# Expert FFN matmuls recast as three float32r passes, with split weights and activations and a new SBUF layout for the expert phase

A Trainium2 kernel in raw Bass, reviewed for correctness before it was run.

## The reference

~~~python
import numpy as np
import jax
import jax.numpy as jnp
def _softmax(x, axis=-1):
    return jax.nn.softmax(x, axis=axis)
def _gelu(x):
    return jax.nn.gelu(x, approximate=True)
def _silu(x):
    return jax.nn.silu(x)
def _sigmoid(x):
    return jax.nn.sigmoid(x)
def _layernorm(x, axis=-1, eps=1e-05):
    m = jnp.mean(x, axis=axis, keepdims=True)
    v = jnp.var(x, axis=axis, keepdims=True)
    return (x - m) / jnp.sqrt(v + eps)
def _scatter_add(tgt, idx, src, axis=0):
    return tgt.at[idx].add(src)
def _segment_sum(src, seg, n):
    return jax.ops.segment_sum(src, seg, n)
kernel_name = 'mk_gnn_ffn_d1_gnn_r8_1e1fb0'
def setup_inputs(seed: int=0):
    np.random.seed(seed)
    _w = jnp.asarray
    def _rec_inputs():
        import jax
        import jax.numpy as jnp
        _gk = jax.random.key(seed)
        x = -0.0002117 + 1 * jax.random.normal(jax.random.fold_in(_gk, 1), (12500, 256), jnp.float32)
        src = jax.random.randint(jax.random.fold_in(_gk, 2), (200000,), 0, 12500, jnp.int32)
        dst = jnp.minimum((12500 * jax.random.uniform(jax.random.fold_in(_gk, 3), (200000,)) ** 2.0).astype(jnp.int32), 99999)
        _o = jnp.argsort(dst, stable=True)
        src = src[_o]
        dst = dst[_o]
        edge_weight = jax.random.uniform(jax.random.fold_in(_gk, 12), (200000,), jnp.float32, 0.0, 1)
        return (x, src, dst, edge_weight)
    x, src, dst, edge_weight = _rec_inputs()
    def _L0_gnn_setup():
        import jax, jax.numpy as jnp
        import numpy as np
        N = 12500
        E = 200000
        D_IN = 256
        D_OUT = 256
        key = jax.random.key(seed)
        ks = jax.random.split(key, 8)
        stdv1 = 1.0 / np.sqrt(D_IN)
        stdv2 = 1.0 / np.sqrt(D_OUT)
        return {'x': jax.random.normal(ks[0], (N, D_IN), dtype=jnp.float32), 'edge_val': jax.random.uniform(ks[1], (E,), dtype=jnp.float32), 'W1': jax.random.uniform(ks[2], (D_OUT, D_IN), minval=-stdv1, maxval=stdv1, dtype=jnp.float32), 'b1': jax.random.uniform(ks[3], (D_OUT,), minval=-stdv1, maxval=stdv1, dtype=jnp.float32), 'W2': jax.random.uniform(ks[4], (D_OUT, D_OUT), minval=-stdv2, maxval=stdv2, dtype=jnp.float32), 'b2': jax.random.uniform(ks[5], (D_OUT,), minval=-stdv2, maxval=stdv2, dtype=jnp.float32), 'eps': jnp.zeros((1,), dtype=jnp.float32), 'edge_src': jax.random.randint(ks[6], (E,), 0, N, dtype=jnp.int32), 'edge_dst': jax.random.randint(ks[7], (E,), 0, N, dtype=jnp.int32)}
    _L0_gnn_all = _L0_gnn_setup()
    _L0_gnn_in = {k: v for k, v in _L0_gnn_all.items() if k in ('W1', 'b1', 'W2', 'b2', 'eps')}
    del _L0_gnn_all
    def _L0_ffn_setup():
        import jax, jax.numpy as jnp
        import numpy as np
        B, S, D, E, H, K = (4, 512, 256, 8, 512, 2)
        key = jax.random.key(seed)
        ks = jax.random.split(key, 6)
        x = jax.random.normal(ks[0], (B, S, D), jnp.float32)
        Wg = jax.random.normal(ks[1], (D, E), jnp.float32) * 0.02
        bg = jnp.zeros((E,), jnp.float32)
        W1 = jax.random.normal(ks[2], (E, D, H), jnp.float32) * 0.02
        b1 = jnp.zeros((E, H), jnp.float32)
        W2 = jax.random.normal(ks[3], (E, H, D), jnp.float32) * 0.02
        b2 = jnp.zeros((E, D), jnp.float32)
        return {'x': x, 'Wg': Wg, 'bg': bg, 'W1': W1, 'b1': b1, 'W2': W2, 'b2': b2}
    _L0_ffn_all = _L0_ffn_setup()
    _L0_ffn_in = {k: v for k, v in _L0_ffn_all.items() if k in ('Wg', 'bg', 'W1', 'b1', 'W2', 'b2')}
    del _L0_ffn_all
    return {'x': x, 'src': src, 'dst': dst, 'edge_weight': edge_weight, 'L0_gnn_W1': _L0_gnn_in['W1'], 'L0_gnn_b1': _L0_gnn_in['b1'], 'L0_gnn_W2': _L0_gnn_in['W2'], 'L0_gnn_b2': _L0_gnn_in['b2'], 'L0_gnn_eps': _L0_gnn_in['eps'], 'L0_ffn_Wg': _L0_ffn_in['Wg'], 'L0_ffn_bg': _L0_ffn_in['bg'], 'L0_ffn_W1': _L0_ffn_in['W1'], 'L0_ffn_b1': _L0_ffn_in['b1'], 'L0_ffn_W2': _L0_ffn_in['W2'], 'L0_ffn_b2': _L0_ffn_in['b2']}
def reference(x, src, dst, edge_weight, L0_gnn_W1, L0_gnn_b1, L0_gnn_W2, L0_gnn_b2, L0_gnn_eps, L0_ffn_Wg, L0_ffn_bg, L0_ffn_W1, L0_ffn_b1, L0_ffn_W2, L0_ffn_b2):
    import jax
    import jax.numpy as jnp
    def _L0_gnn_ref(x, edge_val, W1, b1, W2, b2, eps, edge_src, edge_dst):
        import jax, jax.numpy as jnp
        import numpy as np
        N = 12500
        E = 200000
        D_IN = 256
        D_OUT = 256
        msgs = edge_val[:, None] * x[edge_src]
        agg = jax.ops.segment_sum(msgs, edge_dst, num_segments=N)
        support = (1.0 + eps) * x + agg
        h = jax.nn.relu(support @ W1.T + b1)
        return h @ W2.T + b2
    def _L0_ffn_ref(x, Wg, bg, W1, b1, W2, b2):
        import jax, jax.numpy as jnp
        import numpy as np
        B, S, D, E, H, K = (4, 512, 256, 8, 512, 2)
        Bv, Sv, Dv = x.shape
        gate_scores = x @ Wg + bg
        _, idx = jax.lax.top_k(gate_scores, K)
        mask = jax.nn.one_hot(idx, E, dtype=x.dtype).sum(axis=-2)
        xf = x.reshape(-1, Dv)
        mf = mask.reshape(-1, E)
        h = jax.nn.gelu(jnp.einsum('td,edh->teh', xf, W1) + b1[None], approximate=False)
        y = jnp.einsum('teh,ehd->ted', h, W2) + b2[None]
        out = jnp.einsum('ted,te->td', y, mf)
        return out.reshape(Bv, Sv, Dv)
    x = x + _L0_gnn_ref(_layernorm(x, axis=-1), edge_weight, L0_gnn_W1, L0_gnn_b1, L0_gnn_W2, L0_gnn_b2, L0_gnn_eps, src, dst)
    x = x + _L0_ffn_ref(_layernorm(x, axis=-1)[None], L0_ffn_Wg, L0_ffn_bg, L0_ffn_W1, L0_ffn_b1, L0_ffn_W2, L0_ffn_b2)[0]
    return x
_drawn_inputs = setup_inputs
def setup_inputs(seed=0):
    import zlib
    import numpy as np
    out = dict(_drawn_inputs(seed))
    spreads = {'L0_ffn_bg': (0.0, 0.1), 'L0_ffn_b1': (0.0, 0.1), 'L0_ffn_b2': (0.0, 0.1)}
    factors = {'L0_gnn_b1': 2.868}
    for name, (base, spread) in spreads.items():
        noise = np.random.default_rng([zlib.crc32(name.encode()), seed]).standard_normal(out[name].shape)
        drawn = base * np.exp(spread * noise) if base else spread * noise
        out[name] = jnp.asarray(drawn.astype(out[name].dtype))
    for name, factor in factors.items():
        out[name] = (out[name] * factor).astype(out[name].dtype)
    return out
~~~

## The kernel before

This version passed the check below.

Parts that the change does not touch are left out, as marked.

~~~python
from contextlib import ExitStack
import concourse.bass as bass
from concourse import mybir
ALU = mybir.AluOpType
ACT = mybir.ActivationFunctionType
AX = mybir.AxisListType
F32 = mybir.dt.float32
BF16 = mybir.dt.bfloat16
I32 = mybir.dt.int32
U32 = mybir.dt.uint32
P = 128
N = 12500
E = 200000
D = 256
H = 512
NE = 8
NT = 98
LAST = N - 97 * P
NW = NT * P
EPS = 1e-05
CH = 1563
KG = 4
NG = 391
CHP = NG * KG
WIN = 128
BMAX = N - WIN
NBK = 25
RS = 12800
TT = 256
NTI = 105
DUMMY = 8
XROWS = NE * RS + DUMMY * TT
RING = 24
SR = 8
DX = 260
XB = 3
NB = 6
TB = 4
YB = 3
ITEMS = []
for _g in range(NG):
    ITEMS.append(("g", _g))
    if _g % 8 == 7 and _g // 8 < NBK:
        ITEMS.append(("o", _g // 8))
IB = 4
def rows_of(t):
    return LAST if t == NT - 1 else P
def tiles_of(k):
    return list(range(4 * k, min(4 * k + 4, NT)))
def units(k):
    if k == NBK - 1:
        return [(P, NT - 2, 1), (LAST, NT - 1, 1)]
    return [(P, 4 * k, 2), (P, 4 * k + 2, 2)]
def width_of(k):
    return min(512, N - 512 * k)
def gnn_moe(nc, x, src, dst, ew, gW1, gb1, gW2, gb2, geps, Wg, bg, fW1, fb1, fW2, fb2, out):
    st = nc.dram_tensor("norms", (P, NT * 2), F32, kind="Internal").ap()
    xs = nc.dram_tensor("expert_rows", (XROWS, DX), F32, kind="Internal").ap()
    with ExitStack() as ctx:
        def sb(name, shape, dt=F32):
            return ctx.enter_context(nc.sbuf_tensor(name, shape, dt))
        def sem(name):
            return ctx.enter_context(nc.semaphore(name))
        sup = sb("sup", [P, 2, NW])
        ident = sb("ident", [P, P])
        iotai = sb("iotai", [P, P], I32)
        iotaf = sb("iotaf", [P, P])
        pcol = sb("pcol", [P, 1])
        ltri = sb("ltri", [P, P], BF16)
        onesb = sb("onesb", [P, P], BF16)
        onesr = sb("onesr", [1, P])
        idente = sb("idente", [P, P])
        zrow = sb("zrow", [P, DX])
        ids = sb("ids", [P, 4 * 25], I32)
        W1T = sb("W1T", [P, 2, D])
        W2T = sb("W2T", [P, 2, D])
        b1c = sb("b1c", [P, 2])
        b2b = sb("b2b", [P, D])
        epsc = sb("epsc", [P, 2])
        Wgs = sb("Wgs", [P, 2, NE])
        bgb = sb("bgb", [P, NE])
        slots = sb("slots", [P, 4 * 25, 2], I32)
        hT = sb("hT", [P, 2, 2, 512])
        xb = sb("xb", [P, XB, 4, D])
        AW = 16640
        arena = sb("arena", [P, AW])
        used = [0]
        def region(words, parts=P):
            a = used[0]
            used[0] = a + words + (-words) % 8
            assert used[0] <= AW, used[0]
            return arena[0:parts, a:a + words]
        srcT = region(CHP).bitcast(I32)
        wT = region(CHP)
        rel = region(CHP)
        basei = region(NG + 1, 1)[:, 0:NG].bitcast(I32)
        dsti, ju = (xb.rearrange("p b s d -> p (b s d)")[:, 0:CHP] for _ in range(2))
        dsti = dsti.bitcast(I32)
        jv = hT.rearrange("p b m n -> p (b m n)")[:, 0:CHP]
        gring = region(RING * D).rearrange("p (r d) -> p r d", r=RING)
# ... lines 101 to 109 left out
        gbad = region(NG + 1)[:, 0:NG // 2 + 1].bitcast(BF16)[:, 0:NG]
        gflag = region(NG + 1, 1)[:, 0:NG].bitcast(I32)
        flagf = region(8, 1)
        flagi = region(8, 1)[:, 0:1].bitcast(I32)
        col = region(8)
        used[0] = 0
        x2n = region(NB * 4 * DX).rearrange("p (b s d) -> p b s d", b=NB, s=4)
        x2T = region(2 * 4 * P).rearrange("p (b s k n) -> p b s k n", b=2, s=2, k=2)
        lg, mx8, ix8 = (region(4 * NBK * NE).rearrange("p (t e) -> p t e", e=NE) for _ in range(3))
        ix8 = ix8.bitcast(U32)
        ixf = region(4 * NBK * 2).rearrange("p (t e) -> p t e", e=2)
        oh = region(2 * 4 * NBK * NE).rearrange("p (j t e) -> p j t e", j=2, e=NE)
        cmp = region(2 * NTI * NE, 1).rearrange("p (a t e) -> p a t e", a=2, e=NE)
        used[0] = 0
        w1c = region(2 * 2 * H).rearrange("p (b k h) -> p b k h", b=2, k=2)
        b2t = region(NE * D).rearrange("p (e d) -> p e d", e=NE)
        b1t = region(NE * 4).rearrange("p (e j) -> p e j", e=NE)
        xt = region(TB * 2 * DX).rearrange("p (b s d) -> p b s d", b=TB, s=2)
        xtT = region(2 * 2 * TT).rearrange("p (b k n) -> p b k n", b=2, k=2)
        gT = region(2 * 4 * TT).rearrange("p (b j n) -> p b j n", b=2, j=4)
        yt = region(YB * 2 * D).rearrange("p (b s d) -> p b s d", b=YB, s=2)
        w1t = sup[:, 0, 0:NE * 2 * H].rearrange("p (e k h) -> p e k h", e=NE, k=2)
        w2t = sup[:, 1, 0:NE * 4 * D].rearrange("p (e j d) -> p e j d", e=NE, j=4)
        bst = sb("bst", [P, 4 * 25, 6])
        mv = sb("mv", [P, 4 * 25, 2])
        rsd = sb("rsd", [P, 4 * 25, 2])
        am = sb("am", [P, 4 * 25, NE], BF16)
        asum = sb("asum", [P, NBK + 1, NE], BF16)
        ared = sb("ared", [P, NE])
        eoff = sb("eoff", [P, NE])
        rk = sb("rk", [P, 4, NE])
        rt = sb("rt", [P, 2, 4, NE])
        slf = sb("slf", [P, 2, 4])
        cnt = sb("cnt", [P, NE])
        zf = sb("zf", [P, 2, NE])
        zi = sb("zi", [P, 2, NE], I32)
        tei = sb("tei", [1, 2, NE], I32)
        tef = sb("tef", [1, NE])
        cum = sb("cum", [1, 2, NE])
        tab = sb("tab", [1, 5, NTI + 7])
        tabi = sb("tabi", [1, 2, NTI + 7], I32)
        ps = ctx.enter_context(nc.psum_tensor("ps", [P, 8, 512], F32))
        s_cst = sem("s_cst")
        s_src = sem("s_src")
        s_ef = sem("s_ef")
        s_w = sem("s_w")
        s_fl = sem("s_fl")
        s_rel = sem("s_rel")
        s_bi = sem("s_bi")
        s_bp = sem("s_bp")
        s_z = sem("s_z")
        s_xl = [sem(f"s_xl{i}") for i in range(2)]
        s_v1 = sem("s_v1")
# ... lines 163 to 189 left out
        s_lg = sem("s_lg")
        s_am = sem("s_am")
        s_k = sem("s_k")
        s_kr = sem("s_kr")
        s_sl = sem("s_sl")
        s_sc = [sem(f"s_sc{i}") for i in range(NB)]
        s_cn = sem("s_cn")
        s_tb = sem("s_tb")
        s_zs = sem("s_zs")
        s_wl = sem("s_wl")
        s_tl = [sem(f"s_tl{i}") for i in range(TB)]
        s_wc = sem("s_wc")
        s_tt = sem("s_tt")
        s_te = sem("s_te")
        s_ht = sem("s_ht")
        s_gt = sem("s_gt")
        s_yt = sem("s_yt")
        s_ye = sem("s_ye")
        s_ac = [sem(f"s_ac{i}") for i in range(2)]
        def slot_counts(slots, each):
            now, to = [0] * slots, []
            for k in range(NBK):
                now[k % slots] += each(k)
                to.append(now[k % slots])
            return to, now
        def parts(k):
            return 16 * (1 + (NT - 1 in tiles_of(k)))
        SCB, SCN = slot_counts(NB, lambda k: 32 * len(tiles_of(k)))
        XBB, XBN = slot_counts(XB, parts)
        def experts_of(engine, i, names):
            if i % 7 == 0:
                names.extend(nc.values_load_multi_w_load_instructions(
# ... lines 222 to 235 left out
        def _(sp):
            sp.dma_start(srcT, src).then_inc(s_src, 16)
            sp.dma_start(dsti, dst).then_inc(s_ef, 16)
            sp.dma_start(wT, ew).then_inc(s_ef, 16)
            for k in range(NBK):
                b = k % 2
                if k >= 2:
                    sp.wait_ge(s_po, k - 1)
                r0 = 512 * k
                n = len([t for t in tiles_of(k) if t != NT - 1])
                sp.dma_start(xin[:, b, 0:n, :], x[r0:r0 + n * P, :].rearrange("(t p) d -> p t d", p=P)).then_inc(s_xl[b], 16)
                if NT - 1 in tiles_of(k):
                    sp.dma_start(xin[0:LAST, b, n, :], x[97 * P:N, :]).then_inc(s_xl[b], 16)
            sp.wait_ge(s_n1, ITEMS.index(("o", NBK - 1)) + 1)
            sp.dma_start(st, own.rearrange("p t a -> p (t a)")).then_inc(s_st, 16)
            sp.wait_ge(s_rel, 1)
            def xload(k):
                b = k % XB
                if k >= XB:
                    sp.wait_ge(s_xo[b], XBB[k - XB])
                    sp.wait_ge(s_n2, min(4 * (k - XB) + 4, NT))
                full = [t for t in tiles_of(k) if t != NT - 1]
                sp.dma_start(xb[:, b, 0:len(full), :],
                             x[512 * k:512 * k + P * len(full), :].rearrange("(t p) d -> p t d", p=P)).then_inc(s_xb[b], 16)
                if NT - 1 in tiles_of(k):
                    sp.dma_start(xb[0:LAST, b, len(full), :], x[97 * P:N, :]).then_inc(s_xb[b], 16)
            for k in range(XB):
                xload(k)
            for k in range(NBK):
                b = k % XB
                sp.wait_ge(s_x2, 2 * k + 2)
                full = [t for t in tiles_of(k) if t != NT - 1]
                sp.dma_start(out[512 * k:512 * k + P * len(full), :].rearrange("(t p) d -> p t d", p=P),
                             xb[:, b, 0:len(full), :]).then_inc(s_xo[b], 16)
                if NT - 1 in tiles_of(k):
                    sp.dma_start(out[97 * P:N, :], xb[0:LAST, b, len(full), :]).then_inc(s_xo[b], 16)
                if k + XB < NBK:
                    xload(k + XB)
                if k % 2 == 1 and k // 2 < NE:
                    e = k // 2
                    sp.wait_ge(s_h, 2 * k + 2)
                    sp.dma_start(w1t[:, e, :, :], fW1[e, :, :].rearrange("(k p) h -> p k h", p=P)).then_inc(s_wl, 16)
                    sp.dma_start(w2t[:, e, :, :], fW2[e, :, :].rearrange("(j p) d -> p j d", p=P)).then_inc(s_wl, 16)
            for b in range(NB):
                sp.wait_ge(s_sc[b], SCN[b])
            sp.wait_ge(s_tb, 1)
            ends = nc.values_load_multi_w_load_instructions(
                zi[0:1, 0, :], engines=[mybir.EngineType.SP], min_val=0, max_val=XROWS - TT,
                skip_runtime_bounds_check_because="at most 12500 rows past an expert's first")[1]
            for r in ends:
                sp.dma_start(xs[bass.ds(r, TT), :].rearrange("(s p) d -> p s d", p=P),
                             zrow[:, :].rearrange("p (a d) -> p a d", a=1).to_broadcast((P, 2, DX))).then_inc(s_zs, 16)
            sp.dma_start(b1t[:, :, :], fb1.rearrange("e p j -> p e j")).then_inc(s_wl, 16)
            sp.dma_start(b2t[:, :, :], fb2.rearrange("(a e) d -> a e d", a=1).to_broadcast((P, NE, D))).then_inc(s_wl, 16)
            sp.wait_ge(s_tb, 2)
            sp.wait_ge(s_zs, 16 * NE)
            sp.wait_ge(s_fl, 16)
            ro = []
            def load(i):
                if i % 7 == 0:
                    ro.extend(nc.values_load_multi_w_load_instructions(
                        tabi[0:1, 1, i:i + 7], engines=[mybir.EngineType.SP], min_val=0, max_val=XROWS - TT,
                        skip_runtime_bounds_check_because="the tables are made from counts that sum to 25000")[1])
                r = ro[i]
                b = i % TB
                if i >= TB:
                    sp.wait_ge(s_ac[i % 2], 32 * ((i - TB) // 2 + 1))
                sp.dma_start(xt[:, b, :, :], xs[bass.ds(r, TT), :].rearrange("(s p) d -> p s d", p=P)).then_inc(s_tl[b], 16)
            for i in range(NTI):
                load(i)
        @block.gpsimd
        def _(pool):
            pool.memset(ident[:, :], 0.0).then_inc(s_cst, 1)
            pool.memset(ltri[:, :], 1.0).then_inc(s_cst, 1)
            pool.iota(iotai[:, :], pattern=[[1, P]], base=0, channel_multiplier=0).then_inc(s_cst, 1)
            pool.memset(onesb[:, :], 1.0).then_inc(s_cst, 1)
            pool.memset(onesr[:, :], 1.0).then_inc(s_cst, 1)
            pool.memset(zrow[:, 0:D], 0.0).then_inc(s_cst, 1)
            pool.memset(zrow[:, D:DX].bitcast(I32), N).then_inc(s_cst, 1)
            pool.iota(ids[:, :], pattern=[[P, 4 * 25]], base=0, channel_multiplier=1).then_inc(s_cst, 1)
            pool.wait_ge(s_cst, 8)
            pool.affine_select(out=ident[:, :], in_=ident[:, :], compare_op=ALU.not_equal, fill=1.0, base=0,
                               pattern=[[-1, P]], channel_multiplier=1).then_inc(s_cst, 1)
            pool.affine_select(out=ltri[:, :], in_=ltri[:, :], compare_op=ALU.is_gt, fill=0.0, base=0,
                               pattern=[[1, P]], channel_multiplier=-1).then_inc(s_cst, 1)
            pool.iota(zi[:, 0, 0:1], pattern=[[0, 1]], base=0, channel_multiplier=1).then_inc(s_cst, 1)
            pool.wait_ge(s_cst, 11)
            pool.tensor_copy(pcol[:, :], zi[:, 0, 0:1]).then_inc(s_cst, 1)
            pool.wait_ge(s_src, 16)
            for c in range(CH):
                if c >= RING:
                    pool.wait_ge(s_pa, c - RING + 1)
                pool.indirect_dma_start(gring[:, c % RING, :], None, x,
                                        bass.IndirectOffsetOnAxis(ap=srcT[:, c:c + 1], axis=0)).then_inc(s_g[c % RING], 16)
            def spread(k):
                ts = tiles_of(k)
                if k >= NB:
                    pool.wait_ge(s_sc[k % NB], SCB[k - NB])
                pool.tensor_copy(x2n[:, k % NB, 0:len(ts), D:DX].bitcast(I32),
                                 ids[:, ts[0]:ts[-1] + 1].rearrange("p (t a) -> p t a", a=1).to_broadcast((P, len(ts), DX - D))).then_inc(s_id, 1)
                pool.wait_ge(s_id, k + 1)
                pool.wait_ge(s_sl, k + 1)
                for t in ts:
                    r = rows_of(t)
                    for j in range(2):
                        pool.indirect_dma_start(xs, bass.IndirectOffsetOnAxis(ap=slots[0:r, t, j:j + 1], axis=0),
                                                x2n[0:r, k % NB, t % 4, :], None).then_inc(s_sc[k % NB], 16)
            pool.wait_ge(s_res, 1)
            for k in range(NBK):
                spread(k)
            for b in range(XB):
                pool.wait_ge(s_xo[b], XBN[b])
            for i in range(NTI):
                pool.wait_ge(s_ye, i + 1)
                if i >= 1:
                    pool.wait_ge(s_ac[(i - 1) % 2], 32 * ((i - 1) // 2 + 1))
                for s in range(2):
                    pool.indirect_dma_start(out, bass.IndirectOffsetOnAxis(ap=xt[:, i % TB, s, D:D + 1].bitcast(I32), axis=0),
                                            yt[:, i % YB, s, :], None, bounds_check=N - 1, oob_is_err=False,
                                            compute_op=ALU.add).then_inc(s_ac[i % 2], 16)
            for b in range(2):
                pool.wait_ge(s_ac[b], 32 * ((NTI + 1 - b) // 2))
        @block.scalar
        def _(act):
            act.dma_start(W1T[:, :, :], gW1.rearrange("(k p) m -> p k m", p=P)).then_inc(s_w, 16)
            act.dma_start(W2T[:, :, :], gW2.rearrange("(k p) m -> p k m", p=P)).then_inc(s_w, 16)
            act.dma_start(b1c[:, :], gb1.rearrange("(m p) -> p m", p=P), allow_slow_non_contiguous=True).then_inc(s_w, 16)
            act.dma_start(b2b[:, :], gb2.rearrange("(a d) -> a d", a=1).to_broadcast((P, D))).then_inc(s_w, 16)
            act.dma_start(epsc[:, 0:1], geps.rearrange("(a d) -> a d", a=1).to_broadcast((P, 1))).then_inc(s_w, 16)
            act.dma_start(Wgs[:, :, :], Wg.rearrange("(k p) e -> p k e", p=P)).then_inc(s_w, 16)
            act.dma_start(bgb[:, :], bg.rearrange("(a d) -> a d", a=1).to_broadcast((P, NE))).then_inc(s_w, 16)
            act.wait_ge(s_cst, 8)
            act.dma_start(xs[NE * RS:XROWS, :].rearrange("(q p) d -> p q d", p=P),
                          zrow[:, :].rearrange("p (a d) -> p a d", a=1).to_broadcast((P, DUMMY * 2, DX))).then_inc(s_fl, 16)
            for h in range(2):
                act.activation(sup[:, h, :], zrow[:, 0:1].to_broadcast((P, NW)), ACT.Copy).then_inc(s_z, 1)
            def norm(i):
                kind, g = ITEMS[i]
# ... lines 374 to 388 left out
            act.wait_ge(s_add, NG)
            act.wait_ge(s_ao, NBK)
            act.wait_ge(s_rel, 1)
            act.wait_ge(s_st, 16)
# ... lines 393 to 395 left out
            with act.If(flag > 0):
                norms = st.rearrange("p (t a) -> (p t) a", a=2)
                with act.register("part") as preg, act.register("tile") as treg, act.register("w_bits") as wreg, act.register("base_node") as breg, act.Fori(0, NG, 1) as g0:
                    with act.If(act.value_load(gflag[0:1, bass.ds(g0, 1)]) > 0):
# ... lines 400 to 402 left out
                        with act.Fori(0, P, 1) as p0:
                            with act.Fori(0, KG, 1) as q0:
# ... lines 405 to 408 left out
                                def one():
                                    act.reg_alu(preg, s, P - 1, ALU.bitwise_and)
                                    act.reg_alu(treg, s, 7, ALU.logical_shift_right)
                                    n = act.snap(act.snap(preg) * NT + act.snap(treg))
                                    act.dma_start(col[:, 4:6], norms[bass.ds(n, 1), :].to_broadcast((P, 2))).then_inc(s_rd, 16)
                                    act.dma_start(col[:, 0:2], x[bass.ds(s, 1), :].rearrange("a (k p) -> p (a k)", p=P),
                                                  allow_slow_non_contiguous=True).then_inc(s_rd, 16)
# ... lines 416 to 420 left out
                                    act.wait_ge(s_rc, 1)
                                    act.activation(col[:, 2:4], col[:, 0:2], ACT.Copy, scale=wreg).then_inc(s_rc, 1)
                                    act.wait_ge(s_rc, 2)
                                    for h in range(2):
# ... lines 425 to 433 left out
            def relu(k):
                for m in range(2):
                    act.wait_ge(s_h, 2 * k + m + 1)
                    if k >= 2 and m == 0:
                        act.wait_ge(s_r, 2 * (k - 1))
                    act.activation(hT[:, k % 2, m, 0:width_of(k)], ps[:, m, 0:width_of(k)], ACT.Relu,
                                   bias=b1c[:, m:m + 1]).then_inc(s_hr, 1)
            def root(k):
                act.wait_ge(s_v2, k + 1)
                act.activation(rsd[:, 4 * k:4 * k + len(tiles_of(k)), 0],
                               rsd[:, 4 * k:4 * k + len(tiles_of(k)), 1], ACT.Sqrt).then_inc(s_q2, 1)
            def evac(k):
                for i, (r, t, n) in enumerate(units(k)):
                    act.wait_ge(s_t2, 2 * k + i + 1)
                    if k >= 1:
                        act.wait_ge(s_l, 2 * (k - 1) + i + 1)
                    act.activation(x2T[:, i, 0:n, :, 0:r],
                                   ps[:, 4 + i, 0:n * D].rearrange("p (s k n) -> p s k n", s=n, k=2)[:, :, :, 0:r],
                                   ACT.Copy).then_inc(s_e2, 1)
            relu(0)
            for k in range(NBK + 2):
                if 1 <= k <= NBK:
                    root(k - 1)
                if k + 1 < NBK:
                    relu(k + 1)
                if k >= 2:
                    evac(k - 2)
            ex = []
            act.wait_ge(s_tb, 2)
            act.wait_ge(s_wl, 16 * (2 * NE + 2))
            for i in range(NTI):
                b = i % 2
                w = experts_of(mybir.EngineType.Activation, i, ex)
                if i >= 2:
                    act.wait_ge(s_yt, i - 1)
                for j in range(4):
                    act.wait_ge(s_ht, 4 * i + j // 2 * 2 + 2)
                    act.activation(gT[:, b, j, :], ps[:, 2 * b + j // 2, TT * (j % 2):TT * (j % 2) + TT], ACT.Gelu,
                                   bias=b1t[:, bass.ds(w, 1), j:j + 1].rearrange("p e j -> p (e j)")).then_inc(s_gt, 1)
        @block.tensor
        def _(pe):
            pe.wait_ge(s_cst, 10)
            pe.wait_ge(s_bi, 1)
            pe.matmul(ps[:, 2, 0:NG], onesr[:, :], basef, start=True, stop=True).then_inc(s_bp, 1)
            pe.wait_ge(s_bi, 2)
            pe.matmul(ps[0:1, 3, 0:NG], onesb[:, 0:1], gbad, start=True, stop=True).then_inc(s_bp, 1)
            pe.wait_ge(s_rel, 1)
            pe.wait_ge(s_bi, 3)
            tiles = 0
            for i, (kind, g) in enumerate(ITEMS):
                if kind == "g":
                    if g >= 2:
                        pe.wait_ge(s_add, g - 1)
                    for q in range(size(i)):
# ... lines 488 to 490 left out
                        for h in range(2):
                            last = pe.matmul(ps[:, 2 * (g % 2) + h, 0:WIN], gring[:, c % RING, h * P:(h + 1) * P],
                                             sring[:, c % SR, :], start=(q == 0), stop=(q == size(i) - 1))
                        last.then_inc(s_pa, 1)
                else:
                    if g >= 2:
                        pe.wait_ge(s_ao, g - 1)
                    for q in range(size(i)):
                        r = rows_of(4 * g + q)
                        pe.wait_ge(s_nm, tiles + q + 1)
                        for h in range(2):
                            last = pe.matmul(ps[:, 4 + 2 * (g % 2) + h, q * P:(q + 1) * P], xin[0:r, g % 2, q, h * P:(h + 1) * P],
                                             idente[0:r, :], start=True, stop=True)
                    last.then_inc(s_po, 1)
                tiles += size(i)
            def hidden(k):
# ... lines 507 to 509 left out
                for m in range(2):
                    if k >= 1:
                        pe.wait_ge(s_hr, 2 * (k - 1) + m + 1)
                    for kk in range(2):
                        last = pe.matmul(ps[:, m, 0:width_of(k)], W1T[:, kk, m * P:(m + 1) * P], wide(k)[:, kk, :],
                                         start=(kk == 0), stop=(kk == 1))
                    last.then_inc(s_h, 1)
            def rows(k):
                pe.wait_ge(s_hr, 2 * k + 2)
                for i, (r, t0, n) in enumerate(units(k)):
                    if k >= 1:
                        pe.wait_ge(s_x2, 2 * (k - 1) + i + 1)
                    for t in range(t0, t0 + n):
                        o = P * (t % 4)
                        for kk in range(2):
                            last = pe.matmul(ps[0:r, 2 + i, (t - t0) * D:(t - t0 + 1) * D], hT[:, k % 2, kk, o:o + r],
                                             W2T[:, kk, :], start=(kk == 0), stop=(kk == 1))
                    last.then_inc(s_r, 1)
            def flip(k):
                for i, (r, t0, n) in enumerate(units(k)):
# ... lines 530 to 532 left out
                    for t in range(t0, t0 + n):
                        for h in range(2):
                            o = (t - t0) * D + h * P
                            last = pe.transpose(ps[:, 4 + i, o:o + r], x2n[0:r, k % NB, t % 4, h * P:(h + 1) * P],
                                                ident[0:r, 0:r])
                    last.then_inc(s_t2, 1)
            def scores(k):
                if k >= 1:
                    pe.wait_ge(s_lg, k)
                for i, (r, t0, n) in enumerate(units(k)):
                    pe.wait_ge(s_e2, 2 * k + i + 1)
                    for t in range(t0, t0 + n):
                        for kk in range(2):
                            last = pe.matmul(ps[0:r, 6, (t % 4) * NE:(t % 4 + 1) * NE], x2T[:, i, t - t0, kk, 0:r],
                                             Wgs[:, kk, :], start=(kk == 0), stop=(kk == 1))
                    last.then_inc(s_l, 1)
            def ranks(k):
                pe.wait_ge(s_am, k + 1)
# ... lines 551 to 553 left out
                for t in ts:
# ... lines 555 to 559 left out
                    last = pe.matmul(o, ltri[0:P, 0:r], am[:, t, :], start=False, stop=True)
                last.then_inc(s_k, 1)
            hidden(0)
            for k in range(NBK + 3):
# ... lines 564 to 571 left out
                if k >= 3:
                    ranks(k - 3)
            pe.wait_ge(s_sl, NBK)
            pe.matmul(ps[:, 7, 0:NE], onesb[:, :], asum[:, NBK, :], start=True, stop=True).then_inc(s_cn, 1)
            def turn(i):
                b = i % 2
                pe.wait_ge(s_tl[i % TB], 16 * (i // TB + 1))
                if i >= 2:
                    pe.wait_ge(s_te, i - 1)
                for s in range(2):
                    for h in range(2):
                        last = pe.transpose(ps[:, 4 + b, h * TT + s * P:h * TT + (s + 1) * P],
                                            xt[:, i % TB, s, h * P:(h + 1) * P], ident[:, :])
                last.then_inc(s_tt, 1)
            def up(i):
                b = i % 2
                pe.wait_ge(s_te, i + 1)
                pe.wait_ge(s_wc, i + 1)
                if i >= 2:
                    pe.wait_ge(s_gt, 4 * (i - 1))
                for j in range(4):
                    for k in range(2):
                        last = pe.matmul(ps[:, 2 * b + j // 2, TT * (j % 2):TT * (j % 2) + TT],
                                         w1c[:, b, k, j * P:(j + 1) * P], xtT[:, b, k, :], start=(k == 0), stop=(k == 1))
                    last.then_inc(s_ht, 1)
            def down(i):
                b = i % 2
                w = experts_of(mybir.EngineType.PE, i, ex)
                pe.wait_ge(s_gt, 4 * i + 4)
                if i >= 2:
                    pe.wait_ge(s_ye, i - 1)
                for s in range(2):
                    for j in range(4):
                        last = pe.matmul(ps[:, 6 + b, s * D:(s + 1) * D], gT[:, b, j, s * P:(s + 1) * P],
                                         w2t[:, bass.ds(w, 1), j, :].rearrange("p e d -> p (e d)"), start=(j == 0), stop=(j == 3))
                last.then_inc(s_yt, 1)
            ex = []
            pe.wait_ge(s_tb, 2)
            pe.wait_ge(s_wl, 16 * 2 * NE)
            turn(0)
            for i in range(NTI + 1):
                if i < NTI:
                    up(i)
                if i + 1 < NTI:
                    turn(i + 1)
                if i >= 1:
                    down(i - 1)
        @block.vector
        def _(dve):
            links = [0]
            def link(ins):
# ... lines 623 to 656 left out
            def stats(ap, t):
                r = rows_of(t)
                dve.bn_stats(bst[0:r, t, :], ap).then_inc(s_ch, 1)
                links[0] += 1
            bases = {}
            def add(g):
# ... lines 663 to 674 left out
                o = sup[:, :, bass.ds(bases.pop(g), WIN)]
                dve.tensor_tensor(o, o, ps[:, 2 * (g % 2):2 * (g % 2) + 2, 0:WIN], ALU.add).then_inc(s_add, 1)
                adds[0] += 1
            def addown(k):
# ... lines 679 to 683 left out
                o = sup[:, :, 512 * k:512 * k + w]
                dve.tensor_tensor(o, o, ps[:, 4 + 2 * (k % 2):6 + 2 * (k % 2), 0:w], ALU.add).then_inc(s_ao, 1)
                adds[1] += 1
            def rows_at(i):
# ... lines 688 to 708 left out
            for i in range(len(ITEMS) + 3):
                if i < len(ITEMS):
                    kind, g = ITEMS[i]
                    n = size(i)
                    if kind == "o":
                        dve.wait_ge(s_xl[g % 2], 16 * (g // 2 + 1) + (16 if g == NBK - 1 else 0))
                    for q, r, ap in rows_at(i):
                        if kind == "g":
# ... lines 717 to 749 left out
            def first(k):
# ... lines 751 to 763 left out
                for t in ts:
                    r = rows_of(t)
                    dve.bn_aggr(mv[0:r, t, :], bst[0:r, t, :]).then_inc(s_ch, 1)
                    links[0] += 1
                dve.wait_ge(s_ch, links[0])
                dve.tensor_scalar(rsd[:, ts[0]:ts[-1] + 1, 1], mv[:, ts[0]:ts[-1] + 1, 1], EPS, None,
                                  ALU.add).then_inc(s_v2, 1)
            def second(k):
# ... lines 772 to 774 left out
                if k >= NB:
                    dve.wait_ge(s_sc[k % NB], SCB[k - NB])
                for t in ts:
                    r = rows_of(t)
                    dve.tensor_scalar(x2n[0:r, k % NB, t % 4, 0:D], xb[0:r, k % XB, t % 4, :], mv[0:r, t, 0:1],
                                      rsd[0:r, t, 0:1], ALU.subtract, ALU.mult).then_inc(s_n2, 1)
            def batches(k):
                ts = tiles_of(k)
# ... lines 783 to 791 left out
            def third(k):
# ... lines 793 to 819 left out
                link(dve.tensor_reduce(ared[:, :], am[:, 4 * k:4 * k + 4, :].rearrange("p t e -> p e t"), AX.X, ALU.add))
                dve.tensor_tensor(asum[:, k + 1, :], asum[:, k, :], ared[:, :], ALU.add).then_inc(s_am, 1)
                dve.wait_ge(s_am, k + 1)
            def fourth(k):
# ... lines 824 to 855 left out
            link(dve.tensor_scalar(zf[:, 0, :], zf[:, 0, :], pcol[:, 0:1], None, ALU.add))
            dve.tensor_copy(zi[:, 0, :], zf[:, 0, :]).then_inc(s_tb, 1)
            link(dve.tensor_scalar(tei[:, 0, :], cnt[0:1, :], float(TT - 1), None, ALU.add))
            link(dve.tensor_scalar(tei[:, 1, :], tei[:, 0, :], 8, None, ALU.logical_shift_right))
# ... lines 860 to 868 left out
            def along(ap):
                return ap.rearrange("p (t e) -> p t e", t=1).to_broadcast((1, NTI, NE))
            link(dve.tensor_tensor(cmp[:, 0, :, :], it.rearrange("p (t e) -> p t e", e=1).to_broadcast((1, NTI, NE)),
                                   along(cum[:, a, :]), ALU.is_ge))
            link(dve.tensor_tensor(cmp[:, 1, :, :], cmp[:, 0, :, :], along(tef[:, :]), ALU.mult))
            link(dve.tensor_reduce(ei, cmp[:, 0, :, :], AX.X, ALU.add))
            link(dve.tensor_reduce(ro, cmp[:, 1, :, :], AX.X, ALU.add))
            link(dve.tensor_tensor(t1, it, ro, ALU.subtract))
            link(dve.tensor_scalar(t1, t1, float(TT), None, ALU.mult))
            link(dve.tensor_scalar(t2, ei, float(RS), None, ALU.mult))
            link(dve.tensor_tensor(t3, t1, t2, ALU.add))
            link(dve.tensor_copy(tabi[:, 1, 0:NTI], t3))
            link(dve.tensor_scalar(t1, ei, float(NE - 1), None, ALU.min))
            dve.tensor_copy(tabi[:, 0, 0:NTI], t1).then_inc(s_tb, 1)
            def evac(i):
                b = i % 2
                dve.wait_ge(s_tt, i + 1)
                if i >= 2:
                    dve.wait_ge(s_ht, 4 * (i - 1))
                dve.tensor_copy(xtT[:, b, :, :].rearrange("p k n -> p (k n)"), ps[:, 4 + b, :]).then_inc(s_te, 1)
            def bring(i):
                w = experts_of(mybir.EngineType.DVE, i, ex)
                if i >= 2:
                    dve.wait_ge(s_ht, 4 * (i - 1))
                dve.tensor_copy(w1c[:, i % 2, :, :], w1t[:, bass.ds(w, 1), :, :].rearrange("p e k h -> p (e k) h")).then_inc(s_wc, 1)
            def outp(i):
                b = i % 2
                dve.wait_ge(s_yt, i + 1)
                if i >= YB:
                    dve.wait_ge(s_ac[(i - YB) % 2], 32 * ((i - YB) // 2 + 1))
                w = ex[i]
                dve.tensor_tensor(yt[:, i % YB, :, :], ps[:, 6 + b, :].rearrange("p (s d) -> p s d", s=2),
                                  b2t[:, bass.ds(w, 1), :].to_broadcast((P, 2, D)),
                                  ALU.add).then_inc(s_ye, 1)
            ex = []
            dve.wait_ge(s_wl, 16 * (2 * NE + 2))
            evac(0)
            bring(0)
            for i in range(NTI + 1):
                if i + 1 < NTI:
                    evac(i + 1)
                    bring(i + 1)
                if i >= 1:
                    outp(i - 1)
_INS = ["x", "src", "dst", "edge_weight", "L0_gnn_W1", "L0_gnn_b1", "L0_gnn_W2", "L0_gnn_b2", "L0_gnn_eps",
        "L0_ffn_Wg", "L0_ffn_bg", "L0_ffn_W1", "L0_ffn_b1", "L0_ffn_W2", "L0_ffn_b2"]
def layout(inputs):
    import numpy as _np
    a = {n: _np.asarray(inputs[n]) for n in _INS}
    for n, mode in (("src", "constant"), ("dst", "edge"), ("edge_weight", "constant")):
        a[n] = _np.pad(a[n], (0, CHP * P - E), mode=mode).reshape(CHP, P).T
    for n in ("L0_gnn_W1", "L0_gnn_W2"):
        a[n] = a[n].T
    a["L0_ffn_b1"] = a["L0_ffn_b1"].reshape(NE, 4, P).transpose(0, 2, 1)
    return {n: _np.ascontiguousarray(v) for n, v in a.items()}
def kernel(**inputs):
    import concourse.bacc as _bacc
# ... lines 926 to 928 left out
    for name, a in layout(inputs).items():
        arrays[f"in_{name}"] = a
        args.append(nc.dram_tensor(f"in_{name}", a.shape, mybir.dt.from_np(a.dtype), kind="ExternalInput").ap())
    args.append(nc.dram_tensor("out_rows", (N, D), F32, kind="ExternalOutput").ap())
# ... lines 933 to 936 left out
~~~

## The change

The expert phase stops using plain fp32 matmuls. Each weight, token tile and gelu output is cut into a float32r head and a float32r remainder, and each product is summed from head×head, head×remainder and remainder×head in PSUM. The cutting is shared among ScalarE, VectorE and GpSimd, with two-deep buffers and new semaphores. `sup` and the arena are released early, so that the expert-phase tensors, now typed float32r where needed, take over the same SBUF; the token tile ring grows to six, and the rows past each expert's end are filled earlier.

~~~diff
--- before.py
+++ after.py
@@ -4,8 +4,9 @@
 ALU = mybir.AluOpType
 ACT = mybir.ActivationFunctionType
 AX = mybir.AxisListType
 F32 = mybir.dt.float32
+F32R = mybir.dt.float32r
 BF16 = mybir.dt.bfloat16
 I32 = mybir.dt.int32
 U32 = mybir.dt.uint32
 P = 128
@@ -34,9 +35,9 @@
 SR = 8
 DX = 260
 XB = 3
 NB = 6
-TB = 4
+TB = 6
 YB = 3
 ITEMS = []
 for _g in range(NG):
     ITEMS.append(("g", _g))
@@ -60,9 +61,8 @@
         def sb(name, shape, dt=F32):
             return ctx.enter_context(nc.sbuf_tensor(name, shape, dt))
         def sem(name):
             return ctx.enter_context(nc.semaphore(name))
-        sup = sb("sup", [P, 2, NW])
         ident = sb("ident", [P, P])
         iotai = sb("iotai", [P, P], I32)
         iotaf = sb("iotaf", [P, P])
         pcol = sb("pcol", [P, 1])
@@ -81,10 +81,30 @@
         bgb = sb("bgb", [P, NE])
         slots = sb("slots", [P, 4 * 25, 2], I32)
         hT = sb("hT", [P, 2, 2, 512])
         xb = sb("xb", [P, XB, 4, D])
+        bst = sb("bst", [P, 4 * 25, 6])
+        mv = sb("mv", [P, 4 * 25, 2])
+        rsd = sb("rsd", [P, 4 * 25, 2])
+        am = sb("am", [P, 4 * 25, NE], BF16)
+        asum = sb("asum", [P, NBK + 1, NE], BF16)
+        ared = sb("ared", [P, NE])
+        eoff = sb("eoff", [P, NE])
+        rk = sb("rk", [P, 4, NE])
+        rt = sb("rt", [P, 2, 4, NE])
+        slf = sb("slf", [P, 2, 4])
+        cnt = sb("cnt", [P, NE])
+        zf = sb("zf", [P, 2, NE])
+        zi = sb("zi", [P, 2, NE], I32)
+        tei = sb("tei", [1, 2, NE], I32)
+        tef = sb("tef", [1, NE])
+        cum = sb("cum", [1, 2, NE])
+        tab = sb("tab", [1, 5, NTI + 7])
+        tabi = sb("tabi", [1, 2, NTI + 7], I32)
         AW = 16640
-        arena = sb("arena", [P, AW])
+        early = ExitStack()
+        sup = early.enter_context(nc.sbuf_tensor("sup", [P, 2, NW], F32))
+        arena = early.enter_context(nc.sbuf_tensor("arena", [P, AW], F32))
         used = [0]
         def region(words, parts=P):
             a = used[0]
             used[0] = a + words + (-words) % 8
@@ -119,36 +139,23 @@
         ix8 = ix8.bitcast(U32)
         ixf = region(4 * NBK * 2).rearrange("p (t e) -> p t e", e=2)
         oh = region(2 * 4 * NBK * NE).rearrange("p (j t e) -> p j t e", j=2, e=NE)
         cmp = region(2 * NTI * NE, 1).rearrange("p (a t e) -> p a t e", a=2, e=NE)
-        used[0] = 0
-        w1c = region(2 * 2 * H).rearrange("p (b k h) -> p b k h", b=2, k=2)
-        b2t = region(NE * D).rearrange("p (e d) -> p e d", e=NE)
-        b1t = region(NE * 4).rearrange("p (e j) -> p e j", e=NE)
-        xt = region(TB * 2 * DX).rearrange("p (b s d) -> p b s d", b=TB, s=2)
-        xtT = region(2 * 2 * TT).rearrange("p (b k n) -> p b k n", b=2, k=2)
-        gT = region(2 * 4 * TT).rearrange("p (b j n) -> p b j n", b=2, j=4)
-        yt = region(YB * 2 * D).rearrange("p (b s d) -> p b s d", b=YB, s=2)
-        w1t = sup[:, 0, 0:NE * 2 * H].rearrange("p (e k h) -> p e k h", e=NE, k=2)
-        w2t = sup[:, 1, 0:NE * 4 * D].rearrange("p (e j d) -> p e j d", e=NE, j=4)
-        bst = sb("bst", [P, 4 * 25, 6])
-        mv = sb("mv", [P, 4 * 25, 2])
-        rsd = sb("rsd", [P, 4 * 25, 2])
-        am = sb("am", [P, 4 * 25, NE], BF16)
-        asum = sb("asum", [P, NBK + 1, NE], BF16)
-        ared = sb("ared", [P, NE])
-        eoff = sb("eoff", [P, NE])
-        rk = sb("rk", [P, 4, NE])
-        rt = sb("rt", [P, 2, 4, NE])
-        slf = sb("slf", [P, 2, 4])
-        cnt = sb("cnt", [P, NE])
-        zf = sb("zf", [P, 2, NE])
-        zi = sb("zi", [P, 2, NE], I32)
-        tei = sb("tei", [1, 2, NE], I32)
-        tef = sb("tef", [1, NE])
-        cum = sb("cum", [1, 2, NE])
-        tab = sb("tab", [1, 5, NTI + 7])
-        tabi = sb("tabi", [1, 2, NTI + 7], I32)
+        early.close()
+        w1t = sb("w1t", [P, NE, 2, H])
+        w1c = sb("w1c", [P, 2, 2, 2, H], F32R)
+        sb("gap", [P, NW - NE * 2 * H - 8 * H])
+        w2t = sb("w2t", [P, NE, 4, D])
+        w2c = sb("w2c", [P, 2, 2, 4, D], F32R)
+        sb("gap2", [P, NW - NE * 4 * D - 16 * D])
+        xtT = sb("xtT", [P, 2, 2, 2, TT], F32R)
+        gT = sb("gT", [P, 2, 2, 4, TT], F32R)
+        gf = sb("gf", [P, 2, 4, TT])
+        xt = sb("xt", [P, TB, 2, DX])
+        yt = sb("yt", [P, YB, 2, D])
+        b2t = sb("b2t", [P, NE, D])
+        b1t = sb("b1t", [P, NE, 4])
+        CUTS = ((0, 0), (0, 1), (1, 0))
         ps = ctx.enter_context(nc.psum_tensor("ps", [P, 8, 512], F32))
         s_cst = sem("s_cst")
         s_src = sem("s_src")
         s_ef = sem("s_ef")
@@ -198,8 +205,13 @@
         s_zs = sem("s_zs")
         s_wl = sem("s_wl")
         s_tl = [sem(f"s_tl{i}") for i in range(TB)]
         s_wc = sem("s_wc")
+        s_wh = sem("s_wh")
+        s_wr = sem("s_wr")
+        s_xh = sem("s_xh")
+        s_gh = sem("s_gh")
+        s_gl = sem("s_gl")
         s_tt = sem("s_tt")
         s_te = sem("s_te")
         s_ht = sem("s_ht")
         s_gt = sem("s_gt")
@@ -275,17 +287,17 @@
                     e = k // 2
                     sp.wait_ge(s_h, 2 * k + 2)
                     sp.dma_start(w1t[:, e, :, :], fW1[e, :, :].rearrange("(k p) h -> p k h", p=P)).then_inc(s_wl, 16)
                     sp.dma_start(w2t[:, e, :, :], fW2[e, :, :].rearrange("(j p) d -> p j d", p=P)).then_inc(s_wl, 16)
-            for b in range(NB):
-                sp.wait_ge(s_sc[b], SCN[b])
             sp.wait_ge(s_tb, 1)
             ends = nc.values_load_multi_w_load_instructions(
                 zi[0:1, 0, :], engines=[mybir.EngineType.SP], min_val=0, max_val=XROWS - TT,
                 skip_runtime_bounds_check_because="at most 12500 rows past an expert's first")[1]
             for r in ends:
                 sp.dma_start(xs[bass.ds(r, TT), :].rearrange("(s p) d -> p s d", p=P),
                              zrow[:, :].rearrange("p (a d) -> p a d", a=1).to_broadcast((P, 2, DX))).then_inc(s_zs, 16)
+            for b in range(NB):
+                sp.wait_ge(s_sc[b], SCN[b])
             sp.dma_start(b1t[:, :, :], fb1.rearrange("e p j -> p e j")).then_inc(s_wl, 16)
             sp.dma_start(b2t[:, :, :], fb2.rearrange("(a e) d -> a e d", a=1).to_broadcast((P, NE, D))).then_inc(s_wl, 16)
             sp.wait_ge(s_tb, 2)
             sp.wait_ge(s_zs, 16 * NE)
@@ -344,16 +356,28 @@
             for k in range(NBK):
                 spread(k)
             for b in range(XB):
                 pool.wait_ge(s_xo[b], XBN[b])
+            ex = []
+            def rest(i):
+                b = i % 2
+                w = experts_of(mybir.EngineType.Pool, i, ex)
+                pool.wait_ge(s_wh, i + 1)
+                pool.tensor_tensor(w2c[:, b, 1, :, :], w2t[:, bass.ds(w, 1), :, :].rearrange("p e j d -> p (e j) d"),
+                                   w2c[:, b, 0, :, :].bitcast(F32), ALU.subtract).then_inc(s_wr, 1)
+            pool.wait_ge(s_tb, 2)
+            rest(0)
+            rest(1)
             for i in range(NTI):
                 pool.wait_ge(s_ye, i + 1)
                 if i >= 1:
                     pool.wait_ge(s_ac[(i - 1) % 2], 32 * ((i - 1) // 2 + 1))
                 for s in range(2):
                     pool.indirect_dma_start(out, bass.IndirectOffsetOnAxis(ap=xt[:, i % TB, s, D:D + 1].bitcast(I32), axis=0),
                                             yt[:, i % YB, s, :], None, bounds_check=N - 1, oob_is_err=False,
                                             compute_op=ALU.add).then_inc(s_ac[i % 2], 16)
+                if i + 2 < NTI:
+                    rest(i + 2)
             for b in range(2):
                 pool.wait_ge(s_ac[b], 32 * ((NTI + 1 - b) // 2))
         @block.scalar
         def _(act):
@@ -460,17 +484,30 @@
                     evac(k - 2)
             ex = []
             act.wait_ge(s_tb, 2)
             act.wait_ge(s_wl, 16 * (2 * NE + 2))
+            def rounded(i):
+                b = i % 2
+                act.wait_ge(s_tt, i + 1)
+                if i >= 2:
+                    act.wait_ge(s_ht, 4 * (i - 1))
+                act.activation(xtT[:, b, 0, :, :].rearrange("p k n -> p (k n)"), ps[:, 4 + b, :], ACT.Copy).then_inc(s_xh, 1)
+            rounded(0)
             for i in range(NTI):
                 b = i % 2
                 w = experts_of(mybir.EngineType.Activation, i, ex)
                 if i >= 2:
-                    act.wait_ge(s_yt, i - 1)
+                    act.wait_ge(s_gl, i - 1)
                 for j in range(4):
                     act.wait_ge(s_ht, 4 * i + j // 2 * 2 + 2)
-                    act.activation(gT[:, b, j, :], ps[:, 2 * b + j // 2, TT * (j % 2):TT * (j % 2) + TT], ACT.Gelu,
+                    act.activation(gf[:, b, j, :], ps[:, 2 * b + j // 2, TT * (j % 2):TT * (j % 2) + TT], ACT.Gelu,
                                    bias=b1t[:, bass.ds(w, 1), j:j + 1].rearrange("p e j -> p (e j)")).then_inc(s_gt, 1)
+                if i + 1 < NTI:
+                    rounded(i + 1)
+                if i >= 2:
+                    act.wait_ge(s_yt, i - 1)
+                act.wait_ge(s_gt, 4 * i + 4)
+                act.activation(gT[:, b, 0, :, :], gf[:, b, :, :], ACT.Copy).then_inc(s_gh, 1)
         @block.tensor
         def _(pe):
             pe.wait_ge(s_cst, 10)
             pe.wait_ge(s_bi, 1)
@@ -590,25 +627,26 @@
                 if i >= 2:
                     pe.wait_ge(s_gt, 4 * (i - 1))
                 for j in range(4):
                     for k in range(2):
-                        last = pe.matmul(ps[:, 2 * b + j // 2, TT * (j % 2):TT * (j % 2) + TT],
-                                         w1c[:, b, k, j * P:(j + 1) * P], xtT[:, b, k, :], start=(k == 0), stop=(k == 1))
+                        for c, (cw, cx) in enumerate(CUTS):
+                            last = pe.matmul(ps[:, 2 * b + j // 2, TT * (j % 2):TT * (j % 2) + TT],
+                                             w1c[:, b, cw, k, j * P:(j + 1) * P], xtT[:, b, cx, k, :],
+                                             start=(k == 0 and c == 0), stop=(k == 1 and c == 2))
                     last.then_inc(s_ht, 1)
             def down(i):
                 b = i % 2
-                w = experts_of(mybir.EngineType.PE, i, ex)
-                pe.wait_ge(s_gt, 4 * i + 4)
+                pe.wait_ge(s_gl, i + 1)
+                pe.wait_ge(s_wr, i + 1)
                 if i >= 2:
                     pe.wait_ge(s_ye, i - 1)
                 for s in range(2):
                     for j in range(4):
-                        last = pe.matmul(ps[:, 6 + b, s * D:(s + 1) * D], gT[:, b, j, s * P:(s + 1) * P],
-                                         w2t[:, bass.ds(w, 1), j, :].rearrange("p e d -> p (e d)"), start=(j == 0), stop=(j == 3))
+                        for c, (cg, cw) in enumerate(CUTS):
+                            last = pe.matmul(ps[:, 6 + b, s * D:(s + 1) * D], gT[:, b, cg, j, s * P:(s + 1) * P],
+                                             w2c[:, b, cw, j, :], start=(j == 0 and c == 0), stop=(j == 3 and c == 2))
                 last.then_inc(s_yt, 1)
-            ex = []
             pe.wait_ge(s_tb, 2)
-            pe.wait_ge(s_wl, 16 * 2 * NE)
             turn(0)
             for i in range(NTI + 1):
                 if i < NTI:
                     up(i)
@@ -881,17 +919,28 @@
             link(dve.tensor_scalar(t1, ei, float(NE - 1), None, ALU.min))
             dve.tensor_copy(tabi[:, 0, 0:NTI], t1).then_inc(s_tb, 1)
             def evac(i):
                 b = i % 2
-                dve.wait_ge(s_tt, i + 1)
-                if i >= 2:
-                    dve.wait_ge(s_ht, 4 * (i - 1))
-                dve.tensor_copy(xtT[:, b, :, :].rearrange("p k n -> p (k n)"), ps[:, 4 + b, :]).then_inc(s_te, 1)
-            def bring(i):
+                dve.wait_ge(s_xh, i + 1)
+                dve.tensor_tensor(xtT[:, b, 1, :, :].rearrange("p k n -> p (k n)"), ps[:, 4 + b, :],
+                                  xtT[:, b, 0, :, :].rearrange("p k n -> p (k n)").bitcast(F32), ALU.subtract).then_inc(s_te, 1)
+            def cut1(i):
+                b = i % 2
                 w = experts_of(mybir.EngineType.DVE, i, ex)
                 if i >= 2:
                     dve.wait_ge(s_ht, 4 * (i - 1))
-                dve.tensor_copy(w1c[:, i % 2, :, :], w1t[:, bass.ds(w, 1), :, :].rearrange("p e k h -> p (e k) h")).then_inc(s_wc, 1)
+                full = w1t[:, bass.ds(w, 1), :, :].rearrange("p e k h -> p (e k) h")
+                link(dve.tensor_copy(w1c[:, b, 0, :, :], full))
+                dve.tensor_tensor(w1c[:, b, 1, :, :], full, w1c[:, b, 0, :, :].bitcast(F32), ALU.subtract).then_inc(s_wc, 1)
+            def cut2(i):
+                if i >= 2:
+                    dve.wait_ge(s_yt, i - 1)
+                dve.tensor_copy(w2c[:, i % 2, 0, :, :],
+                                w2t[:, bass.ds(ex[i], 1), :, :].rearrange("p e j d -> p (e j) d")).then_inc(s_wh, 1)
+            def restg(i):
+                b = i % 2
+                dve.wait_ge(s_gh, i + 1)
+                dve.tensor_tensor(gT[:, b, 1, :, :], gf[:, b, :, :], gT[:, b, 0, :, :].bitcast(F32), ALU.subtract).then_inc(s_gl, 1)
             def outp(i):
                 b = i % 2
                 dve.wait_ge(s_yt, i + 1)
                 if i >= YB:
@@ -900,17 +949,27 @@
                 dve.tensor_tensor(yt[:, i % YB, :, :], ps[:, 6 + b, :].rearrange("p (s d) -> p s d", s=2),
                                   b2t[:, bass.ds(w, 1), :].to_broadcast((P, 2, D)),
                                   ALU.add).then_inc(s_ye, 1)
             ex = []
+            dve.wait_ge(s_tb, 2)
+            dve.wait_ge(s_h, 2 * NBK)
             dve.wait_ge(s_wl, 16 * (2 * NE + 2))
-            evac(0)
-            bring(0)
+            for i in range(2):
+                cut1(i)
+                cut2(i)
+                if i == 0:
+                    evac(0)
             for i in range(NTI + 1):
                 if i + 1 < NTI:
                     evac(i + 1)
-                    bring(i + 1)
+                if i < NTI:
+                    restg(i)
+                if i + 2 < NTI:
+                    cut1(i + 2)
                 if i >= 1:
                     outp(i - 1)
+                    if i + 1 < NTI:
+                        cut2(i + 1)
 _INS = ["x", "src", "dst", "edge_weight", "L0_gnn_W1", "L0_gnn_b1", "L0_gnn_W2", "L0_gnn_b2", "L0_gnn_eps",
         "L0_ffn_Wg", "L0_ffn_bg", "L0_ffn_W1", "L0_ffn_b1", "L0_ffn_W2", "L0_ffn_b2"]
 def layout(inputs):
     import numpy as _np
~~~

## The check

The check is the build for the chip, then a run in the instruction-level simulator with its race detector on. The run must end, and the outputs must be finite and agree with the reference within bounds. The ways it can end:

A. it passes
B. a data race: two accesses to the same memory (SBUF, PSUM or DRAM) that nothing orders, a PSUM bank conflict among them
C. a semaphore race: a wait that different increments can meet, or an increment or clear that is not ordered with a wait and can change what the wait sees
D. deadlock or hang: instructions wait on each other for ever, whether the build finds the cycle, the simulator stops, or the run times out
E. NaN or inf turns up in an output or on the way
F. wrong values: finite, but they differ from the reference by more than the check allows
G. a read of memory that was never written or still holds another tile's data, or an access out of bounds
H. the build refuses the kernel: no space, an operand or instruction that the hardware rules do not allow, or a check of the builder such as low-precision accumulation
I. the chip stops the program with an error

## The review, before the run

Riskiest first: the new SBUF overlay, because tensors now lie over memory that earlier phases still use.

**Sup half.** `sup` is 2 × 12544 words. `w1t` 8192 + `w1c` 4096 + `gap` 256 = 12544, and `w2t`, `w2c` and `gap2` give the same. The weight loads therefore still trail `hidden` through `sp.wait_ge(s_h, 2 * k + 2)`. `w1c` and `w2c` cover columns 8192 to 12288, and VectorE first waits `s_h` ≥ 2·NBK = 50. Safe.

**Arena half, middle-phase words.**
- `x2n` 0–6240, `x2T` to 7264
- `lg`/`mx8`/`ix8` to 9664, `ixf` to 9864, `oh` to 11464
- `cmp` 11464–13144, on partition 0 only (2·105·8 = 1680 words)

**Arena half, new expert-phase words.**
- `xtT` 0–2048, `gT` to 6144, `gf` to 8192
- `xt` to 11312 (6·2·260 = 3120), `yt` to 12848
- `b2t` 12848–14896, `b1t` to 14928

`xtT`, `gT` and `gf` are first written after ScalarE waits `s_tb` ≥ 2 and all of `s_wl`, so `x2n`, `x2T` and `lg` are finished. `xt` is loaded after SP's `sp.wait_ge(s_tb, 2)`. `yt` is written by VectorE after its own table work. These are ordered.

`b2t` is not. On partition 0 it shares words 12848–13144 with `cmp`, which is the tail of `cmp[:, 1]` (it starts at 12304), from t = 68 on. SP issues `sp.dma_start(b2t[:, :, :], ...)` after `s_tb` ≥ 1 and the `s_sc` waits, but before `sp.wait_ge(s_tb, 2)`.

VectorE raises `s_tb` to 1 at the `zi` copy. Only afterwards does it write `cmp[:, 1, :, :]` (`ALU.mult` by `along(tef)`) and read it in `tensor_reduce(ro, cmp[:, 1, :, :], ...)`. `s_tb` reaches 2 after both.

The `s_sc` waits do not help: the scatters depend on `s_sl`, which VectorE raised before the table work. VectorE's `s_wl` wait comes later still. So the DMA write is unordered against a VectorE write and a VectorE read of the same bytes. Either `ro` can be corrupted or expert 0/1 biases can be overwritten.

In the earlier layout `b2t` sat at words 2048–4096, inside `x2n`, where the `s_sc` waits were sufficient.

**Fills moved ahead of the `s_sc` waits.** The `zrow` writes cover 256 rows past an expert's count. 12500 + 256 < RS = 12800, so they touch no scattered row.

**Expert pipeline, checked trip by trip.**
- `xtT`: `rounded(i)` waits `s_ht` 4(i−1); `evac` follows `s_xh`; `up` waits `s_te`. `turn(i)` reuses its bank after `s_te` i−1, when both readers are done.
- `w1c`: `cut1` waits `s_ht` 4(i−1), and `link` orders head before remainder.
- `w2c`: `cut2` waits `s_yt` i−1; `rest` waits `s_wh`; `down` waits `s_wr`. GpSimd's read is ordered through `s_wr` and `s_yt`.
- `gf`/`gT`: Gelu waits `s_gl` i−1; the head waits `s_yt` i−1 and `s_gt` 4i+4; `restg` waits `s_gh`.
- `xt`: TB = 6 is even, so the `s_ac[i % 2]` parity and count still match.

**Deadlock.** Trips 0 and 1 go through: `evac(1)` needs `rounded(1)`, which needs only `turn(1)`. `outp(0)` precedes `cut2(2)`, and `rest(2)` follows the scatter of item 0. No cycle found.

**PSUM.** The CUTS passes stay in one group, with start on the first and stop on the last. Groups in a bank run one after another. ScalarE and VectorE read banks 4/5 in turn through `s_xh`.

**Build and numerics.** New tensors total 40016 words against 41728 released. Float32r operands are written by instructions with float32r outputs. The dropped term is remainder×remainder, which is small. Using handles after `early.close()` is a slight build risk.

Least trust: the `b2t` load against `cmp`.

A 5%, B 83%, C 1%, D 2%, E 1%, F 3%, G 1%, H 4%, I 0%.

Forecast: B

## The result

The version failed with a data race.

~~~text
RaceCondition: Single-core race (core 0)
WRITE(b2t) without proper synchronization with prior op READ(arena) which is DVE instruction #7516, but this WRITE is only synchronized with DVE instructions through #7502. The current op is SDMA packets on HWDGE queue of SP (qSPDynamicHW) engines 0,1,2,3,4,5,6,7,8,9,10,11,12,13,14,15 (#107 on engine 0).
Prior Instruction I-48664 : DVE TensorReduce wait:S[s_ch]>=4503 out=[dt.float32@tab_set+112:[[560, 1], [1, 105]]] in=[dt.float32@arena_set+12304:[[16640, 1], [8, 105], [1, 8]]] op=AluOpType.add axis=AxisListType.X  update:S[s_ch]++1
Current Instruction I-317 :  SP DMACopy out=[dt.float32@b2t_set:[[2048, 128], [1, 2048]]] in=[dt.float32@in_L0_ffn_b2_set:[[0, 128], [1, 2048]]] queue=qSPDynamicHW mode=Copy oob_is_err=True cce_op=AluOpType.bypass single_packet=False ant_dge_precooked=True  update:S[s_wl]+=16
~~~

## The repair

A later version passed the same check. Against the failing version:

~~~diff
--- before.py
+++ after.py
@@ -291,21 +291,21 @@
             sp.wait_ge(s_tb, 1)
             ends = nc.values_load_multi_w_load_instructions(
                 zi[0:1, 0, :], engines=[mybir.EngineType.SP], min_val=0, max_val=XROWS - TT,
                 skip_runtime_bounds_check_because="at most 12500 rows past an expert's first")[1]
             for r in ends:
                 sp.dma_start(xs[bass.ds(r, TT), :].rearrange("(s p) d -> p s d", p=P),
                              zrow[:, :].rearrange("p (a d) -> p a d", a=1).to_broadcast((P, 2, DX))).then_inc(s_zs, 16)
             for b in range(NB):
                 sp.wait_ge(s_sc[b], SCN[b])
+            sp.wait_ge(s_tb, 2)
             sp.dma_start(b1t[:, :, :], fb1.rearrange("e p j -> p e j")).then_inc(s_wl, 16)
             sp.dma_start(b2t[:, :, :], fb2.rearrange("(a e) d -> a e d", a=1).to_broadcast((P, NE, D))).then_inc(s_wl, 16)
-            sp.wait_ge(s_tb, 2)
             sp.wait_ge(s_zs, 16 * NE)
             sp.wait_ge(s_fl, 16)
             ro = []
             def load(i):
                 if i % 7 == 0:
                     ro.extend(nc.values_load_multi_w_load_instructions(
                         tabi[0:1, 1, i:i + 7], engines=[mybir.EngineType.SP], min_val=0, max_val=XROWS - TT,
                         skip_runtime_bounds_check_because="the tables are made from counts that sum to 25000")[1])
                 r = ro[i]
~~~

## Why

The change frees `sup` and `arena` with `early.close()` and allocates the expert tensors over the same SBUF. The old code fixed these positions with `region` and with slices of `sup`, and the new code takes them in the order of the `sb(...)` calls. `w1t` to `gap2` use 2·12544 words, exactly the old `sup`, so `xtT` starts at arena word 0.

Counting on from there:
- `xtT` takes 2048 words, `gT` 4096 and `gf` 2048, ending at 8192.
- `xt` takes 6·2·260 = 3120, ending at 11312.
- `yt` takes 1536, ending at 12848.
- `b2t` takes 2048 and covers 12848 to 14896.

In the arena, `cmp` starts at 11464 and has two halves of 105·8 = 840 words on partition 0. Its second half runs from 12304 to 13144. The tool prints the same place: `arena_set+12304` with pattern `[8, 105], [1, 8]`, reduced by add. That is `link(dve.tensor_reduce(ro, cmp[:, 1, :, :], AX.X, ALU.add))`; its output at `tab_set+112` is the second row of `tab`. The 296 shared words hold the entries of `cmp[:, 1]` from t = 68, and in `b2t` all 256 words of expert 0 plus 40 of expert 1.

SP's last direct wait on VectorE before the load is `sp.wait_ge(s_tb, 1)`. VectorE raises that count at `dve.tensor_copy(zi[:, 0, :], zf[:, 0, :])`, before it writes and reduces `cmp`. SP then fills rows, waits on `s_sc`, and issues the `b1t` and `b2t` loads. Its `sp.wait_ge(s_tb, 2)` stood after both. The scatters counted by `s_sc` wait for `s_sl`, not for the tables.

So the DMA is ordered only behind VectorE work before `cmp`. That fits "only synchronized with DVE instructions through #7502" against a reduction at #7516. The text does not name #7502; that it is the `zi` copy is an inference, because some lines between are left out.

The version before was safe because its `b2t` lay at words 2048 to 4096, inside `x2n`, and no expert buffer reached 11464. The missing wait for the second `s_tb` count did no harm there.

The repair moves `sp.wait_ge(s_tb, 2)` ahead of the two loads. The second increment sits on `dve.tensor_copy(tabi[:, 0, 0:NTI], t1)`, behind both reductions in a chain of `link` calls, so the load follows the last use of `cmp`. This adds a real ordering, so it cures the race. It adds no cycle: VectorE waits on `s_wl` only after raising that count.

By the word count `b1t`, at 14896 to 14928, lies beyond `cmp` and did not need the move. The later `s_zs` and `s_fl` waits are unchanged. Moving the `s_sc` waits behind the row fills, part of the failing change, is not the cause: the old order also had only the first `s_tb` count before these loads.

The message names only the read. The multiply that writes `cmp[:, 1, :, :]` is exposed by the same missing wait, but the report does not mention it. The run does not show whether any value came out wrong.

## On a chip

It could do harm: the Trainium skill's page "Trainium Architecture — The Big Picture" says engines run in parallel and that unsynchronised access to the same memory is a real hazard. By the code, a bias load landing between multiply and reduction would spoil `ro` and so the row offsets in `tabi`, and one landing before the multiply would leave wrong biases for experts 0 and 1 on partition 0. SP must first sit through the `s_sc` waits, so VectorE may usually finish in time; nothing shown measures how often it would not.

## The review in hindsight

The forecast was right, and so was the place. The deciding step was to lay the old and new regions out word by word, which put `b2t` across "words 12848–13144" of `cmp`, and then to ask which `s_tb` count SP had seen at that load. The review's start of `cmp[:, 1]` at 12304 is the offset in the tool's message, and the reduction into `ro` that it named is the prior instruction reported.

It also asked whether the `s_sc` waits could order the two indirectly, and ruled that out through `s_sl`. The lines that raise `s_sl` are left out, so that part was inference; the run bears it out. No real flaw shows in the argument that led to the letter.

## What to carry to other kernels

When buffers of a late phase are laid over memory of earlier phases, redo the address sums for every pair, small single-partition scratch included, and list the last reader and writer of each overlapped word. A wait that sufficed at the old address need not suffice at the new one: here `b2t` moved from `x2n` partly onto `cmp`, and its load still waited for the users of `x2n` but not for those of `cmp`. Check which count of a shared semaphore the wait asks for, and whether the last use of the old data comes before or after that increment.
